# A change to a kernel

A Trainium2 kernel in raw Bass. Each change is traced through the code before it is run; then its result is given, and at the end why.

## The inputs

From the reference program:

~~~python
kernel_name = 'mk_early_fusion_d1_tok_img512_r4_66f2b7'
~~~

The reference program's inputs, by name, type and shape:

~~~text
x: float32 [32, 128, 50, 3]
txt: float32 [32, 128, 128]
L0_tok_W0: float32 [3, 64]
L0_tok_as0: float32 [4, 16]
L0_tok_ad0: float32 [4, 16]
L0_tok_bg0: float32 [64]
L0_tok_R0: float32 [3, 64]
L0_tok_g0: float32 [64]
L0_tok_b0: float32 [64]
L0_tok_W1: float32 [64, 128]
L0_tok_as1: float32 [4, 32]
L0_tok_ad1: float32 [4, 32]
L0_tok_bg1: float32 [128]
L0_tok_R1: float32 [64, 128]
L0_tok_g1: float32 [128]
L0_tok_b1: float32 [128]
L0_tok_W2: float32 [128, 64]
L0_tok_as2: float32 [4, 16]
L0_tok_ad2: float32 [4, 16]
L0_tok_bg2: float32 [64]
L0_tok_R2: float32 [128, 64]
L0_tok_g2: float32 [64]
L0_tok_b2: float32 [64]
L0_tok_fpW: float32 [3200, 128]
L0_tok_fpb: float32 [128]
L0_tok_fng: float32 [128]
L0_tok_fnb: float32 [128]
L0_tok_edge_index: int32 [2, 148]
L0_attn_w_k1: float32 [128, 128]
L0_attn_w_k2: float32 [128, 128]
L0_attn_w_v1: float32 [128, 128]
L0_attn_w_v2: float32 [128, 128]
L0_attn_w_q1: float32 [128, 128]
L0_attn_w_q2: float32 [128, 128]
L0_attn_conv_k_w: float32 [128, 1, 4]
L0_attn_conv_k_b: float32 [128]
L0_attn_conv_v_w: float32 [128, 1, 4]
L0_attn_conv_v_b: float32 [128]
L0_attn_conv_q_w: float32 [128, 1, 4]
L0_attn_conv_q_b: float32 [128]
L0_attn_gate_d_w: float32 [128, 128]
L0_attn_gate_d_b: float32 [128]
L0_attn_gate_lr_w: float32 [128, 128]
L0_attn_gate_lr_b: float32 [128]
L0_attn_gate_m_w: float32 [128, 128]
L0_attn_gate_m_b: float32 [128]
L0_attn_w_out: float32 [128, 128]
L0_attn_mem_w1: float32 [256, 128]
L0_attn_mem_w2: float32 [128, 256]
L0_attn_mom1: float32 [256, 128]
L0_attn_mom2: float32 [128, 256]
L0_ffn_router_w: float32 [8, 128]
L0_ffn_w1: float32 [8, 512, 128]
L0_ffn_b1: float32 [8, 512]
L0_ffn_w2: float32 [8, 128, 512]
L0_ffn_b2: float32 [8, 128]
~~~

## The kernel

This version passes the check below. Parts that the changes do not touch are left out, as marked.

~~~python
import numpy as np
import concourse.bass as bass
from concourse import mybir
from contextlib import ExitStack
G, J, DIN = 4096, 50, 3
HEADS = 4
F0, F1, F2 = 64, 128, 64
P = 128
GH = 2
STEPS = G // (P * GH)
J_EDGES = 2 * (J - 1) + J
CJ = 4
NCH = (J + CJ - 1) // CJ
NCOL = CJ * P
JP = NCH * CJ
JS = 10
AR = 3 * JS * HEADS
NT = [NCH, GH * NCH, NCH]
T0 = [0, NCH, 3 * NCH]
TASKS = 4 * NCH
AGG = TASKS - NCH
TOK = GH * 2 * P
E, FF = 8, 512
MT = FF // P
HID = 256
GROUPS1, GROUPS2 = (J + 1) * 7, (J + 1) * 4
GROUPS = GROUPS1 + GROUPS2
VR = GH * NCH
SR = 8 * NCH
C1S = (NCH + 1) // 2
SR1 = C1S * GH * 8
RR = 3 * VR
NEG = -3.0e38
EPS = 1e-5
def joints(c):
    return min(CJ, J - CJ * c)
def task(l, n):
    return (n // GH, n % GH) if l == 1 else (n, None)
def build(nc, A, out):
    fp32, bf16, i32, u32 = mybir.dt.float32, mybir.dt.bfloat16, mybir.dt.int32, mybir.dt.uint32
    ALU, ACT = mybir.AluOpType, mybir.ActivationFunctionType
    ctx = ExitStack()
    with ctx:
        def sb(name, shape, dt=fp32):
            return ctx.enter_context(nc.sbuf_tensor(name, shape, dt))
        def sem(name):
            return ctx.enter_context(nc.semaphore(name))
        consts = {}
        def const(name):
            consts[name] = sb("c_" + name, list(A[name].shape))[:]
            return consts[name]
# ... lines 52 to 54 left out
        def setup_const(name, dtype=fp32):
            p, n = A[name].shape
            consts[name] = X2f[0:p, setup_at[0]:setup_at[0] + n].bitcast(dtype)
            setup_at[0] += n
            return consts[name]
# ... lines 60 to 73 left out
        VEC = {n: k for k, n in enumerate(["bg1", "bg2", "g0", "b0", "g1", "b1", "g2", "b2",
                                           "cb", "cw0", "cw1", "cw2", "cw3"])}
        FB1 = len(VEC)
        def v(name):
            return vec[:, VEC[name]:VEC[name] + 1]
# ... lines 79 to 86 left out
        bgc = sb("bgc", [P, 2])
        sel1 = sb("sel1b", [AR, JS, P], bf16)
        sel2 = sb("sel2b", [AR, JS, F2], bf16)
        selr1 = sb("selr1b", [RR, GH * NCH, P], bf16)
        selr2 = sb("selr2b", [RR, NCH, P], bf16)
# ... lines 92 to 95 left out
        NS = GH * (JP + 2) * 8
        R = sb("R", [P, 2 * NS + 6 * N4])
        DX = R[:, 0:2 * NCOL].rearrange("p (a n) -> p a n", a=2)
        DR = R[:, 2 * NCOL:6 * NCOL].rearrange("p (g a n) -> p g a n", g=GH, a=2)
        TA = R[:, 6 * NCOL:8 * NCOL].rearrange("p (a n) -> p a n", a=2)
        S = R[:, 0:NS].rearrange("p (a j r) -> p a j r", a=GH, r=8)
# ... lines 102 to 106 left out
        AT = sb("AT", [AR, 2, GH, 2 * CJ * P], bf16)
        NY = GH * NCH * CJ * 16
        y0 = 2 * MT * TOK + 3 * N4
        Y = X2f[:, y0:y0 + NY].rearrange("p (c a j r) -> p c a j r", c=NCH, a=GH, r=16)
        YT = X2f[:, y0 + NY:y0 + NY + NCH * P]
# ... lines 112 to 116 left out
        Td = X1[:, t0 + 12 * J:t0 + 24 * J].rearrange("p (j r) -> p j r", j=J)
        F0b = X1[:, t0 + 24 * J:t0 + 24 * J + 3 * N4].rearrange("p (a n) -> p a n", a=3)
        m0 = y0 + NY + NCH * P
        M0 = X2f[:, m0:m0 + N4]
        Al0 = X2f[:, m0 + N4:m0 + 3 * N4].rearrange("p (a n) -> p a n", a=2)
        HS = [R[:, k * NCOL:(k + 1) * NCOL] for k in (0, 1, 4)]
        TB = sb("TB", [P, NCOL])
        def edge_scores(l):
            at = X2f[:, 2 * MT * TOK:2 * MT * TOK + 3 * N4] if l < 2 else X1[:, 0:3 * N4]
            return at.rearrange("p (k a n) -> p k a n", k=3, a=GH)
        def score_rows(l):
            at = X2f[0:SR1, 0:2 * NCOL] if l < 2 else X1[0:SR, 4 * NCOL:6 * NCOL]
            return at.rearrange("p (g n) -> p g n", g=2)
        SQ = sb("SQ", [P, 2, NCOL])
        EH = J_EDGES // 2
        EN = SQ[0:EH, 1, 0:4]
        HOT_S = SQ[0:EH, 0, 0:2 * J].rearrange("e (t j) -> e t j", t=2)
        HOT_D = SQ[0:EH, 0, 2 * J:2 * J + 2 * JP].rearrange("e (t j) -> e t j", t=2)
        CN = R[:, 2 * NCOL:2 * NCOL + J * JP // 2].bitcast(bf16).rearrange("p (j i) -> p j i", j=J)
# ... lines 136 to 138 left out
        GM, GD, GW, GR = (R[:, g0 + k * N4:g0 + (k + 1) * N4] for k in range(4))
        GK = SQ[:, 0, 2 * P:2 * P + JP]
        XJ = SQ[:, 1, 0:2 * P].rearrange("p (g n) -> p g n", g=GH)
        HG = SQ[:, 0, 0:2 * P].rearrange("p (g n) -> p g n", g=GH)
        GY = X1[:, 0:GH * J * 12].rearrange("p (g j r) -> p g j r", g=GH, r=12)
        GT4 = X1[:, GH * J * 12:GH * J * 12 + J * 12].rearrange("p (j h d) -> p j h d", h=HEADS, d=DIN)
        NVR = CJ * VR
        VW = TA[0:VR, 1, :]
        VB = TA[:, 0, 0:NVR]
        RV = TB[:, 0:NVR]
        RN = DX[:, 0, 0:NVR]
        RG = DX[:, 1, 0:CJ * RR // 2].bitcast(bf16).rearrange("p (q k n) -> p q k n", q=CJ, k=3)
        RP = sb("RP", [RR, NCOL], bf16)
# ... lines 152 to 159 left out
        XT = R[:, 0:TOK]
        Q1, QD, KN, GT = (X1[:, k * NCOL:(k + 1) * NCOL] for k in range(4))
        QC = sb("QC", [P, GH, 3 + 2 * P])
        QS = SQ[:, 0, :]
        MH = TA
        RT = TB[:]
# ... lines 166 to 172 left out
        HD = X2f[:, 0:2 * MT * TOK].rearrange("p (a m t) -> p a m t", a=2, m=MT)
        bank = [ctx.enter_context(nc.psum_tensor(f"bank{i}", [P, NCOL], fp32)) for i in range(8)]
        bD, bV = bank[0], bank[5]
        bA = [[bank[1], bank[2]], [bank[6], bank[7]]]
        bZ = [bank[3], bank[4]]
        c_loaded = sem("c_loaded")
# ... lines 179 to 190 left out
        at_ps = sem("at_ps")
        at_act = sem("at_act")
        at_dve = sem("at_dve")
        y_pad = sem("y_pad")
        y_ok = sem("y_ok")
        yt_ps = sem("yt_ps")
        yt_sb = sem("yt_sb")
        a_ps = sem("a_ps")
# ... lines 199 to 261 left out
        NCONST = len(consts)
        @block.sync
        def _(sp):
# ... lines 265 to 268 left out
            for gh in range(GH):
                sp.dma_start(X0[:, gh, :, :], A["x"][0, gh]).then_inc(x0_in, 16)
            def step(s, chain):
                sp.wait_ge(y_ok, s + 2)
                for gh in range(GH):
                    sp.dma_start(X0[:, gh, :, :], A["x"][s + 1, gh]).then_inc(x0_in, 16)
                sp.wait_ge(ho_ok, s + 1)
                for gh in range(GH):
                    sp.dma_start(Hf[:, 2 * gh + 1, :], A["txt"][s, gh]).then_inc(txt_in, 16)
# ... lines 278 to 286 left out
        def _(pool):
# ... lines 288 to 296 left out
            nc.gpsimd.memset(Y[:].rearrange("p c a j r -> p (c a j r)"), 1.0).then_inc(y_pad, 1)
            def step(s, chain):
                if chain:
                    pool.wait_ge(parts_ok, s * 2 + 1)
                for c in range(NCH) if chain else ():
                    n = joints(c) * P
                    last = min(NCH - 1, (CJ * c + joints(c)) // CJ)
# ... lines 304 to 323 left out
        def _(pe):
# ... lines 325 to 347 left out
            def keep_warm(k, b=bV):
                for _ in range(k):
                    mm(b[:], sel1[:, 0, :], sel1[:, 0:4, :].rearrange("p j f -> p (j f)"), start=True, stop=True)
            def neighbours_any(s, l):
                nt = NT[l]
                ng = (nt + 3) // 4
                def group(jp1, g):
                    gi = s * GROUPS + (0 if l == 1 else GROUPS1) + jp1 * ng + g
                    pe.wait_ge(g_use, gi + 1)
# ... lines 357 to 368 left out
                with pe.Fori(0, J) as jp:
                    pe.wait_ge(g_parts, (s * 2 + (l - 1)) * J + jp + 1)
                    for gh in range(GH):
                        atp = bank[gh][:].bitcast(bf16)
                        for t in range(2):
                            for q in range(CJ):
                                o = (t * CJ + q) * P
                                nc.tensor.transpose(atp[0:AR, o:o + P],
                                                    Pt[:, gh * CJ + q, t, :, :].rearrange("p k n -> p (k n)"), identb[:])
                    pe.wait_ge(g_xj, (s * 2 + (l - 1)) * J + jp + 1)
# ... lines 379 to 386 left out
                    for g in range(ng):
                        group(jp + 1, g)
                        for n in range(4 * g, min(4 * g + 4, nt)):
                            c, gh = task(l, n)
                            cols, o, b = joints(c) * P, (c // JS) * NCOL, bank[2 + n % 4]
                            if l == 1:
                                last = mm(b[:, 0:cols], sel1[:, c % JS, :], AT[:, 0, gh, o:o + cols], start=True, stop=True)
                            else:
                                for h in range(GH):
                                    last = mm(b[64 * h:64 * h + 64, 0:cols], sel2[:, c % JS, :], AT[:, 0, h, o:o + cols],
                                              start=True, stop=True)
                        last.then_inc(g_mm, 1)
            def step(s, chain):
                pe.wait_ge(y_ok, s + 2)
                pe.wait_ge(hid_sb, s * E * MT + 1)
                for b in range(4):
                    for c in range(4 * b, min(4 * b + 4, NCH)):
# ... lines 404 to 406 left out
                for l in range(3):
                    base, a0 = T0[l], T0[l] - NCH
                    if l == 0:
                        pe.wait_ge(yt_sb, s * 4 + 4)
                    else:
                        pe.wait_ge(sr_sb, s * 2 + l)
                        SC = score_rows(l)
                        nr = SR1 if l == 1 else SR
                        for b in range(2):
                            for q in range(CJ):
                                last = nc.tensor.transpose(bank[6 + b][:, q * nr:q * nr + nr], SC[:, b, q * P:q * P + P],
                                                           ident[0:nr, 0:nr])
                        last.then_inc(s_ps, 1)
                    def alpha_parts():
                        pe.wait_ge(exp_ok, s * 3 + l + 1)
                        keep_warm(32)
                        pe.wait_ge(parts_ok, s * 2 + l)
                        for k in range(4):
                            atp = bA[k // 2][k % 2][:].bitcast(bf16)
                            for t in range(2):
                                for q in range(CJ):
                                    src = Pt[:, k * CJ + q, t, :, :].rearrange("p k n -> p (k n)")
                                    o = (t * CJ + q) * P
                                    last = nc.tensor.transpose(atp[0:AR, o:o + P], src, identb[:])
                            last.then_inc(at_ps, 1)
                        pe.wait_ge(at_act, s * 4 + 2 * l)
                        pe.wait_ge(at_dve, s * 4 + 2 * l)
                    def product_d(n):
                        c, gh = task(l, n)
                        k, cols = a0 + n, joints(c) * P
                        o = c * NCOL
                        if k > 0:
                            pe.wait_ge(d_sb, s * AGG + k)
                        if l == 1:
                            pe.wait_ge(dx_ok, s * NCH + c + 1)
                            mm(bD[:, 0:cols], W1[64 * gh:64 * gh + 64, :], DX[64 * gh:64 * gh + 64, c % 2, 0:cols],
                               start=True, stop=True).then_inc(d_ps, 1)
                        else:
                            mm(bD[0:64, 0:cols], W2[:], X2[:, 0, o:o + cols], start=True, stop=True)
                            mm(bD[64:128, 0:cols], W2[:], X2[:, 1, o:o + cols], start=True, stop=True)\
                                .then_inc(d_ps, 1)
                    def spread_alpha(n):
                        c, gh = task(l, n)
                        k, cols = a0 + n, joints(c) * P
                        if k >= 2:
                            pe.wait_ge(t_ok, s * AGG + k)
                        o = (c // JS) * NCOL
                        for sign in range(2):
                            b = bA[k % 2][sign]
                            if l == 1:
                                last = mm(b[:, 0:cols], sel1[:, c % JS, :], AT[:, sign, gh, o:o + cols], start=True, stop=True)
                            else:
                                for g in range(GH):
                                    last = mm(b[64 * g:64 * g + 64, 0:cols], sel2[:, c % JS, :],
                                              AT[:, sign, g, o:o + cols], start=True, stop=True)
                        last.then_inc(a_ps, 1)
                    def own(n):
                        c, gh = task(l, n)
                        k, cols = base + n, joints(c) * P
                        o = c * NCOL
                        z = bZ[k % 2]
                        if k >= 2:
                            pe.wait_ge(zs_ok, s * TASKS + k - 1)
                            pe.wait_ge(sq_ok, s * TASKS + k - 1)
                        if l == 0:
                            for j in range(joints(c)):
# ... lines 473 to 481 left out
                    def plus_neighbours(n):
                        c, gh = task(l, n)
                        k, cols = base + n, joints(c) * P
                        pe.wait_ge(t_ok, s * AGG + k - NCH + 2)
                        mm(bZ[k % 2][:, 0:cols], (C1 if l == 1 else C2)[:], TA[:, (k - NCH) % 2, 0:cols],
                           start=False, stop=True, skip_group_check=(l == 2)).then_inc(z_ps, 1)
                    def variance(n):
                        c, gh = task(l, n)
                        k, cols = base + n, joints(c) * P
                        pe.wait_ge(sq_ok, s * TASKS + k + 1)
                        row = c if gh is None else gh * NCH + c
                        mm(bV[0:VR, 0:cols], (V1 if l == 1 else V2)[:, VR - 1 - row:2 * VR - 1 - row], SQ[:, k % 2, 0:cols],
                           start=(n == 0), stop=(n == NT[l] - 1), skip_group_check=True).then_inc(v_ps, 1)
                    def spread_rstd(n):
                        c, gh = task(l, n)
                        k, cols = base + n, joints(c) * P
                        if n >= 4:
                            pe.wait_ge(u_ok, s * TASKS + k - 3)
                        sel = selr2[:, c, :] if gh is None else selr1[:, gh * NCH + c, :]
                        mm(bA[n % 2][n // 2 % 2][:, 0:cols], sel, RP[:, 0:cols], start=True, stop=True)\
                            .then_inc(r_ps, 1)
                    def scores(n):
# ... lines 504 to 516 left out
                    def projection(n):
                        pe.wait_ge(x_ok, s * TASKS + base + n + 1)
                        for j in range(CJ * n, CJ * n + joints(n)):
                            for gh in range(GH):
                                r = slice(64 * gh, 64 * gh + 64)
                                last = mm(bank[3 + gh][:, 0:P], X1[r, j * P:j * P + P], fpW[r, j * P:j * P + P],
                                          start=(j == 0), stop=(j == J - 1))
                        if n == NCH - 1:
                            last.then_inc(fp_ps, 1)
                    early = 2 if l and chain else 0
                    for n in range(early):
                        own(n)
                    if l == 2 and chain:
                        product_d(0)
                    if l and chain:
                        alpha_parts()
                    elif l:
                        neighbours_any(s, l)
                    for n in range(NT[l] + 2):
                        if l and n < NT[l] and chain:
                            spread_alpha(n)
                            if l == 1:
# ... lines 539 to 616 left out
                def up(e):
                    for m in range(MT):
                        k = e * MT + m
                        if k >= 4:
                            pe.wait_ge(hid_sb, s * E * MT + k - 2)
                        mm(bank[4 + k % 4][:], w1[:, (e * MT + m) * P:(e * MT + m + 1) * P], XT[:], start=True, stop=True)\
                            .then_inc(hid_ps, 1)
                def down(e):
                    pe.wait_ge(hid_sb, s * E * MT + (e + 1) * MT + 1)
                    if e >= 2:
                        pe.wait_ge(acc_ok, s * E + e)
                    for t in range(4):
                        b = bank[e % 2][:, t * P:t * P + P]
                        for m in range(MT):
                            last = mm(b, HD[:, e % 2, m, t * P:t * P + P], w2[:, (e * MT + m) * P:(e * MT + m + 1) * P],
                               start=(m == 0), stop=(m == MT - 1))
                    last.then_inc(eo_ps, 1)
                up(0)
# ... lines 635 to 656 left out
        def _(act):
            A_ = nc.scalar.activation
            act.wait_ge(setup_ps, 1)
            A_(W0bd[:].rearrange("p j f -> p (j f)"), bank[3][:], ACT.Copy)
            A_(sel1[:].rearrange("p j f -> p (j f)"), sel1f[:], ACT.Copy)
            A_(sel2[:].rearrange("p j f -> p (j f)"), sel2f[:], ACT.Copy)
            A_(selr1[:].rearrange("p j f -> p (j f)"), selr1f[:], ACT.Copy)
            A_(selr2[:].rearrange("p j f -> p (j f)"), selr2f[:], ACT.Copy)
            A_(identb[:], ident[:], ACT.Copy).then_inc(setup_sb, 1)
            def softmax_any(s, l):
                for again in range(2):
                    with act.Fori(0, J) as jp:
                        if l == 1 and again:
                            A_(XJ[:, 0, :], X1[:, bass.ds(jp * P, P)], ACT.Copy).then_inc(g_xj, 1)
                        if l == 2 and again:
                            A_(XJ, X2[:, :, bass.ds(jp * P, P)], ACT.Copy).then_inc(g_xj, 1)
                        act.wait_ge(ge_in, ((s * 3 + l) * 2 + again) * J + jp + 1)
                        A_(GW, GW, ACT.Exp).then_inc(ge_out, 1)
                        if l and again:
                            act.wait_ge(g_tp, (s * 2 + (l - 1)) * J + jp + 1)
                            for gh in range(GH):
                                A_(AT[:, 0, gh, :], bank[gh][0:AR, :].bitcast(bf16), ACT.Copy)
                            if l == 1:
                                A_(HG[:, 0, :], bank[6][:, 0:P], ACT.Copy)
                                A_(HG[:, 1, :], bank[7][:, 0:P], ACT.Copy).then_inc(g_at, 1)
                            else:
                                A_(HG[:, 0, :], bank[6][:, 0:P], ACT.Copy).then_inc(g_at, 1)
            def numerators(s, l, F):
                act.wait_ge(f_ok, s * 3 + l + 1)
                A_(F[:].rearrange("p k n -> p (k n)"), F[:].rearrange("p k n -> p (k n)"), ACT.Exp).then_inc(exp_ok, 1)
            def step(s, chain):
                for l in range(3):
                    base, a0 = T0[l], T0[l] - NCH
                    if l:
                        act.wait_ge(sr_ps, s * 2 + l)
                        SC = score_rows(l)
                        nr = SR1 if l == 1 else SR
                        A_(SC[:, 0, :], bank[3][0:nr, :], ACT.Copy)
                        A_(SC[:, 1, :], bank[4][0:nr, :], ACT.Copy).then_inc(sr_sb, 1)
                        act.wait_ge(s_ps, s * 2 + l)
                        for gh in range(GH):
                            if l == 2:
                                last = A_(S[:, gh, 1:JP + 1, :].rearrange("p (c q) r -> p q c r", q=CJ),
                                          bank[6 + gh][:, 0:CJ * SR].rearrange("p (q c r) -> p q c r", q=CJ, r=8), ACT.Copy)
                            else:
                                for b, chunks in ((0, C1S), (1, NCH - C1S)):
                                    j0 = 1 + CJ * C1S * b
                                    t = bank[6 + b][:, 0:CJ * SR1].rearrange("p (q c g r) -> p q c g r", q=CJ, c=C1S, g=GH)
                                    last = A_(S[:, gh, j0:j0 + CJ * chunks, :].rearrange("p (c q) r -> p q c r", q=CJ),
                                              t[:, :, 0:chunks, gh, :], ACT.Copy)
                        last.then_inc(s_sb, 1)
                    if l and not chain:
                        softmax_any(s, l)
                    if l and chain:
                        numerators(s, l, Fb)
                        for k in range(2):
                            act.wait_ge(at_ps, s * 8 + 4 * (l - 1) + k + 1)
                            A_(AT[:, 0, k, :], bA[0][k][0:AR, :].bitcast(bf16), ACT.Copy).then_inc(at_act, 1)
                    if l == 0:
                        for b in range(4):
                            act.wait_ge(yt_ps, s * 4 + b + 1)
                            n = min(4, NCH - 4 * b) * P
                            A_(YT[:, 4 * b * P:4 * b * P + n], bank[4 + b][:, 0:n], ACT.Copy).then_inc(yt_sb, 1)
                    def take_d(n):
                        c, gh = task(l, n)
                        k, cols = a0 + n, joints(c) * P
                        act.wait_ge(d_ps, s * AGG + k + 2)
                        if l == 1:
                            if n >= 2:
                                act.wait_ge(t_ok, s * AGG + k)
                            A_(DR[:, gh, c % 2, 0:cols], bD[:, 0:cols], ACT.Copy).then_inc(d_sb, 1)
                        else:
                            if n >= 3:
                                act.wait_ge(t_ok, s * AGG + k - 1)
                            A_(HS[c % 3][:, 0:cols], bD[:, 0:cols], ACT.Copy).then_inc(d_sb, 1)
                    def square(n):
                        c, gh = task(l, n)
                        k, cols = base + n, joints(c) * P
                        act.wait_ge(z_ps, s * TASKS + k + 1)
                        if k >= 2:
                            act.wait_ge(v_ps, s * TASKS + k - 1)
                        bias = bgc[:, l - 1:l] if l else 0.0
                        o = c * NCOL
                        dst = X2[:, gh, o:o + cols] if l == 1 else X1[:, o:o + cols]
                        A_(dst, bZ[k % 2][:, 0:cols], ACT.Identity, bias=bias).then_inc(zs_ok, 1)
                        A_(SQ[:, k % 2, 0:cols], bZ[k % 2][:, 0:cols], ACT.Square, bias=bias).then_inc(sq_ok, 1)
                    def gelu(n):
                        c, gh = task(l, n)
                        k, cols = base + n, joints(c) * P
                        o = c * NCOL
                        act.wait_ge(u_ok, s * TASKS + k + 1)
                        dst = X2[:, gh, o:o + cols] if l == 1 else X1[:, o:o + cols]
                        A_(dst, dst, ACT.Gelu, bias=v(f"b{l}"), scale=v(f"g{l}"))\
                            .then_inc(x_ok, 1)
                    if l == 2 and chain:
                        take_d(0)
                    for n in range(NT[l] + 1):
                        if l == 1 and n < NT[l] and chain:
                            take_d(n)
                        if l == 2 and n + 1 < NT[l] and chain:
                            take_d(n + 1)
                        if 1 <= n <= NT[l]:
                            square(n - 1)
                    act.wait_ge(v_ps, s * TASKS + base + NT[l])
                    A_(VW, bV[0:VR, :], ACT.Copy).then_inc(vw_sb, 1)
                    A_(carrier[:, 2:3], mhalf[:], ACT.Gelu)
                    act.wait_ge(rg_ps, s * 3 + l + 1)
                    A_(RP[:], bank[0][0:RR, 0:NCOL // 2].bitcast(bf16), ACT.Copy).then_inc(rp_ok, 1)
                    for n in range(NT[l]):
                        gelu(n)
                act.wait_ge(xt_ps, s * 2 + 1)
                A_(XT[:], bank[1][:], ACT.Copy).then_inc(xt_sb, 1)
                act.wait_ge(q1_ps, s + 1)
                A_(Q1, bank[2][:], ACT.Silu).then_inc(q1_sb, 1)
                act.wait_ge(q2_ps, s + 1)
                A_(QC[:, :, 3:], bank[3][:].rearrange("p (b t) -> p b t", b=GH), ACT.Copy).then_inc(q2_sb, 1)
                act.wait_ge(cv_ok, s + 1)
                A_(QD, QD, ACT.Silu, bias=v("cb")).then_inc(cs_self, 1)
                act.wait_ge(cs_self, s + 1)
                A_(QS, QD, ACT.Square).then_inc(cs_ok, 1)
                for m in range(2):
                    act.wait_ge(mh_ps, s * 2 + m + 1)
                    A_(MH[:, m, :], bank[6 - m][:], ACT.Silu).then_inc(mh_sb, 1)
                act.wait_ge(rt_ps, s + 1)
                A_(RT[:], bank[7][:], ACT.Copy).then_inc(rt_sb, 1)
                if chain:
                    numerators(s + 1, 0, F0b)
                act.wait_ge(xt_ps, s * 2 + 2)
                A_(XT[:], bank[1][:], ACT.Copy).then_inc(xt_sb, 1)
                act.wait_ge(lgm_ok, s + 1)
                A_(LG[:].rearrange("p t e -> p (t e)"), LG[:].rearrange("p t e -> p (t e)"), ACT.Exp)\
                    .then_inc(rexp_ok, 1)
                for k in range(E * MT):
                    e, m = k // MT, k % MT
                    if k == 2 * MT:
                        act.wait_ge(gt_ps, s + 1)
                        A_(GT[0:E, :], bank[3][0:E, :], ACT.Copy).then_inc(gt_sb, 1)
                    act.wait_ge(hid_ps, s * E * MT + k + 1)
                    if e >= 2 and m == 0:
                        act.wait_ge(eo_ps, s * E + e)
                    A_(HD[:, e % 2, m, :], bank[4 + k % 4][:], ACT.Gelu,
                       bias=vec[:, FB1 + k:FB1 + k + 1]).then_inc(hid_sb, 1)
                act.wait_ge(acc_ok, s * E + E + 1)
                for gh in range(GH):
                    act.dma_start(out[s, gh].rearrange("h p d -> p h d"), Ho[:, 2 * gh:2 * gh + 2, :])\
                        .then_inc(stored, 16)
                if not chain:
                    softmax_any(s + 1, 0)
            act.wait_ge(flag_ok, 1)
            graph = act.value_load(flag[0:1, 0:1])
            with act.If(graph == 0):
                numerators(0, 0, F0b)
                with act.Fori(0, STEPS) as s:
                    step(s, True)
            with act.If(graph != 0):
                softmax_any(0, 0)
# ... lines 813 to 816 left out
        def _(dve):
            TT, TS, STT = nc.vector.tensor_tensor, nc.vector.tensor_scalar, nc.vector.scalar_tensor_tensor
            LINKS_ANY = 133
            LINKS_FIRST, LINKS_FIRST_ANY = 25, 9
            LINKS = 225
# ... lines 822 to 834 left out
            for t in range(2):
                TS(HOT_S[:, t, :], iota[0:EH, 0:J], EN[:, t:t + 1], None, ALU.is_equal)
                last = TS(HOT_D[:, t, :], iota[0:EH, :], EN[:, 2 + t:3 + t], None, ALU.is_equal)
            last.then_inc(hot_ok, 1)
            dve.wait_ge(cn_ps, 1)
# ... lines 840 to 851 left out
            def step(s, chain, warm_up=False):
                per_step, first = (LINKS, LINKS_FIRST) if chain else (LINKS_ANY, LINKS_FIRST_ANY)
                links[0] = 0 if warm_up else first
                def link(ins):
                    links[0] += 1
                    ins.then_inc(dve_link, 1)
                    dve.wait_ge(dve_link, s * per_step + links[0])
                def write_y(gh, heads12):
                    for c0, c1 in ((0, NCH - 1), (NCH - 1, NCH)):
                        a, b = CJ * c0, min(CJ * c1, J)
                        w4 = (b - a) // (c1 - c0)
                        for r0, src in ((0, heads12[:, a:b, :]), (12, X0[:, gh, a:b, :])):
                            n = src.shape[2]
                            last = nc.vector.tensor_copy(Y[:, c0:c1, gh, 0:w4, r0:r0 + n],
                                                         src.rearrange("p (c j) r -> p c j r", j=w4))
                    return last
                def sets(fn, rows16, *tensors):
                    for t, (m0, m1) in enumerate(((0, JS), (JS, NCH))):
                        last = fn(lambda k: Pt[:, 0:rows16, t, k, 0:(m1 - m0) * 4],
                                  *(x.rearrange("p (q n) -> p q n", n=NCH * 4)[:, :, m0 * 4:m1 * 4] for x in tensors))
                    return last
# ... lines 873 to 888 left out
                def exponents_chain(l, Fb, Mx):
                    ef = edge_scores(l).rearrange("p k a n -> p (k a n)")
                    ff = Fb[:].rearrange("p k n -> p (k n)")
                    link(STT(ff, ef, 0.2, ef, ALU.mult, ALU.max))
                    link(TT(Mx[:], Fb[:, 0, :], Fb[:, 1, :], ALU.max))
                    link(TT(Mx[:], Mx[:], Fb[:, 2, :], ALU.max))
                    TT(Fb[:], Fb[:], Mx[:].unsqueeze(1).to_broadcast([P, 3, N4]), ALU.subtract).then_inc(f_ok, 1)
                def alphas_chain(t, l, Fb, Mx, Al):
                    dve.wait_ge(exp_ok, t * 3 + l + 1)
                    link(TT(Mx[:], Fb[:, 0, :], Fb[:, 1, :], ALU.add))
                    link(TT(Mx[:], Mx[:], Fb[:, 2, :], ALU.add))
                    link(nc.vector.reciprocal(Mx[:], Mx[:]))
                    link(TT(Al[:], Fb[:, 1:3, :], Mx[:].unsqueeze(1).to_broadcast([P, 2, N4]), ALU.mult))
                def attend_chain(l):
                    edges_chain(l, S)
                    exponents_chain(l, Fb, Mx)
                    alphas_chain(s, l, Fb, Mx, Al)
                    alf, ref = Al.rearrange("p s n -> p (s n)"), Res.rearrange("p s n -> p (s n)")
                    link(sets(lambda part, al, re: nc.vector.tensor_copy(part(0), al), 16, alf, ref))
                    link(sets(lambda part, al, re: TT(re, al, part(0), ALU.subtract), 16, alf, ref))
                    link(sets(lambda part, al, re: nc.vector.tensor_copy(part(1), re), 16, alf, ref))
                    sets(lambda part, al, re: TT(part(2), re, part(1), ALU.subtract), 16, alf, ref).then_inc(parts_ok, 1)
                    for k in range(2):
                        dve.wait_ge(at_ps, s * 8 + 4 * (l - 1) + k + 3)
                        nc.vector.tensor_copy(AT[:, 1, k, :], bA[1][k][0:AR, :].bitcast(bf16))\
                            .then_inc(at_dve, 1)
                def scores_0(gh):
                    sg, s2 = S0[:, gh, 1:J + 1, :], S2[:, gh, 1:J + 1, :]
                    for d in range(DIN):
                        xd = X0[:, gh, :, d:d + 1].to_broadcast([P, J, 8])
                        ad = A0b[:, d:d + 1, :].to_broadcast([P, J, 8])
                        if d == 0:
                            TT(sg, xd, ad, ALU.mult)
                        else:
                            link(TT(s2, xd, ad, ALU.mult))
                            link(TT(sg, sg, s2, ALU.add))
                def pad_scores(S):
                    nc.vector.memset(S[:, :, 0, :], 0.0)
                    link(nc.vector.memset(S[:, :, J + 1:, :], 0.0))
                def coordinates_0(gh):
                    def al(k):
                        o = gh * JP * HEADS
                        return Al0[:, k, o:o + J * HEADS].rearrange("p (j h) -> p j h", h=4)\
                            .unsqueeze(3).to_broadcast([P, J, HEADS, DIN])
                    def heads(a):
                        return a.unsqueeze(2).to_broadcast([P, J, HEADS, DIN])
                    def t4(t):
                        return t[:].rearrange("p j (h d) -> p j h d", h=HEADS)
# ... lines 937 to 940 left out
                    return write_y(gh, Tc)
                def attend_0(t, part):
                    if part == 0:
                        dve.wait_ge(x0_in, t * 32 + 32)
                        scores_0(0)
                    elif part == 1:
                        scores_0(1)
                        nc.vector.tensor_tensor(dX0[:, :, 1:J, :].rearrange("p a j d -> p a (j d)"),
                                                X0[:, :, 1:J, :].rearrange("p a j d -> p a (j d)"),
                                                X0[:, :, 0:J - 1, :].rearrange("p a j d -> p a (j d)"), ALU.subtract)
                        pad_scores(S0)
                    elif not chain:
                        if part == 2:
                            attend_any(t, 0)
                    elif part == 2:
                        edges_chain(0, S0)
                    elif part == 3:
                        exponents_chain(0, F0b, M0)
                    elif part == 4:
                        alphas_chain(t, 0, F0b, M0, Al0)
                    elif part == 5:
                        dve.wait_ge(y_pad, t + 1)
                        link(coordinates_0(0))
                    else:
                        coordinates_0(1).then_inc(y_ok, 1)
                def attend_any(s, l):
                    Sl = S if l else S0
                    def per_gh(x, gh):
                        x = x[:, gh * JP * HEADS:(gh + 1) * JP * HEADS]
                        if l == 0:
                            return x.rearrange("p (j h) -> p j h", h=4)
                        return x.rearrange("p (q m h) -> p q m h", q=CJ, h=4)
                    def order(x):
                        if l == 0:
                            return x
                        return x.rearrange("p (m q) h -> p q m h", q=CJ)
                    def every_joint(x):
                        if l == 0:
                            return x.unsqueeze(1).to_broadcast([P, JP, 4])
                        return x.unsqueeze(1).unsqueeze(1).to_broadcast([P, CJ, NCH, 4])
                    def counts(jp):
                        return order(CN[:, jp, :].unsqueeze(2).to_broadcast([P, JP, 4]))
                    def scores(jp):
                        for gh in range(GH):
                            TT(per_gh(GW, gh), every_joint(Sl[:, gh, jp + 1, 0:4]), order(Sl[:, gh, 1:JP + 1, 4:8]), ALU.add)
                        TS(GK, CN[:, jp, :], 0.0, NEG, ALU.is_equal, ALU.mult)
                        dve.drain()
                        STT(GW, GW, 0.2, GW, ALU.mult, ALU.max)
                        dve.drain()
                        for gh in range(GH):
                            TT(per_gh(GW, gh), per_gh(GW, gh), order(GK.unsqueeze(2).to_broadcast([P, JP, 4])), ALU.add)
                        dve.drain()
                    def numerators(jp, again):
                        scores(jp)
                        TT(GW, GW, GM, ALU.subtract).then_inc(ge_in, 1)
                        dve.wait_ge(ge_out, ((s * 3 + l) * 2 + again) * J + jp + 1)
                        for gh in range(GH):
                            TT(per_gh(GW, gh), per_gh(GW, gh), counts(jp), ALU.mult)
                        dve.drain()
# ... lines 1000 to 1006 left out
                    with dve.Fori(0, J) as jp:
                        numerators(jp, 0)
                        TT(GD, GD, GW, ALU.add)
                        dve.drain()
                    TS(GD, GD, 0.5, None, ALU.max)
                    dve.drain()
                    nc.vector.reciprocal(GD, GD)
                    dve.drain()
                    if l == 0:
                        nc.vector.memset(GY.rearrange("p g j r -> p (g j r)"), 0.0)
                        dve.drain()
                        with dve.Fori(0, J) as jp:
                            numerators(jp, 1)
                            TT(GW, GW, GD, ALU.mult)
                            dve.drain()
# ... lines 1022 to 1035 left out
                    def group(jp1, g, fn):
                        gi = s * GROUPS + (0 if l == 1 else GROUPS1) + jp1 * ng + g
                        dve.wait_ge(g_mm, gi + 1)
                        for n in range(4 * g, min(4 * g + 4, nt)):
                            c, gh = task(l, n)
                            cols, o = joints(c) * P, c * NCOL
                            dst = X2[:, gh, o:o + cols] if l == 1 else X1[:, o:o + cols]
                            last = fn(dst, bank[2 + n % 4][:, 0:cols], gh or 0, joints(c))
                        last.then_inc(g_use, 1)
                    for g in range(ng):
                        group(0, g, lambda dst, src, gh, k: TS(dst, src, -1.0, None, ALU.mult))
                    def add_source(dst, src, gh, k):
                        h = HG[:, gh, :].unsqueeze(1).to_broadcast([P, k, P])
                        TT(TB[:, 0:k * P].rearrange("p (j g) -> p j g", j=k), src.rearrange("p (j g) -> p j g", j=k), h, ALU.mult)
                        dve.drain()
                        last = TT(dst, dst, TB[:, 0:k * P], ALU.add)
                        dve.drain()
                        return last
                    with dve.Fori(0, J) as jp:
                        numerators(jp, 1)
                        TT(GW, GW, GD, ALU.mult)
                        dve.drain()
# ... lines 1058 to 1065 left out
                        for g in range(ng):
                            group(jp + 1, g, add_source)
                def newton(y, v, t, done=None):
                    link(STT(t, y, -0.5, v, ALU.mult, ALU.mult))
                    link(TT(t, t, y, ALU.mult))
                    ins = STT(y, t, 1.5, y, ALU.add, ALU.mult)
                    if done is None:
                        link(ins)
                    else:
                        ins.then_inc(done, 1)
                def rsqrt(y, v, t, done=None):
                    link(TS(t.bitcast(i32), v.bitcast(i32), 1, None, ALU.logical_shift_right))
                    link(TS(y.bitcast(i32), t.bitcast(i32), -1.0, float(0x5f3759df), ALU.mult, ALU.add))
                    for k in range(3):
                        newton(y, v, t, done if k == 2 else None)
                if warm_up:
                    for part in range(7):
                        attend_0(s, part)
                    assert links[0] == first, links[0]
                    return
                for l in range(3):
                    base, a0 = T0[l], T0[l] - NCH
                    if l:
                        dve.wait_ge(s_sb, s * 2 + l)
                        pad_scores(S)
                        if chain:
                            attend_chain(l)
                        else:
                            attend_any(s, l)
                    def neighbours(n):
                        c, gh = task(l, n)
                        k, cols = a0 + n, joints(c) * P
                        slot = gh or 0
                        if not chain:
                            if k >= 2:
                                dve.wait_ge(z_ps, s * TASKS + NCH + k - 1)
# ... lines 1102 to 1119 left out
                        dve.wait_ge(t_ok, s * AGG + k + 1)
                        ap, am = bA[k % 2]
                        ta = TA[:, k % 2, :]
                        TT(ta[:, 0:cols], ap[:, 0:cols], DR[:, slot, c % 2, 0:cols], ALU.mult)
# ... lines 1124 to 1129 left out
                    def normalise(n):
                        c, gh = task(l, n)
                        k, cols = base + n, joints(c) * P
                        o = c * NCOL
                        dve.wait_ge(r_ps, s * TASKS + k + 1)
                        dst = X2[:, gh, o:o + cols] if l == 1 else X1[:, o:o + cols]
                        TT(dst, dst, bA[n % 2][n // 2 % 2][:, 0:cols], ALU.mult).then_inc(u_ok, 1)
                    if l:
                        for n in range(NT[l]):
                            neighbours(n)
                    dve.wait_ge(vt_ps, s * 3 + l + 1)
                    link(TS(VB, bank[0][:, 0:NVR], EPS, None, ALU.add))
                    rsqrt(RV, VB, RN)
                    vp, rp = (x.rearrange("p (q n) -> p q n", q=CJ) for x in (VB, RV))
# ... lines 1144 to 1150 left out
                def stats(srcs):
                    n = len(srcs)
                    for t, src in enumerate(srcs):
                        last = nc.vector.bn_stats(st[:, t, :], src)
                    link(last)
                    nc.vector.memset(carrier[:, 1:2], 0.0)
                    for t in range(n):
                        last = nc.vector.bn_aggr(mv[:, t, :], st[:, t, :])
                    link(last)
                    link(TS(rv[:, 0:n], mv[:, 0:n, 1], EPS, None, ALU.add))
                    rsqrt(rs[:, 0:n], rv[:, 0:n], rt[:, 0:n])
                dve.wait_ge(fp_ps, s + 1)
                pose = Hf[:].rearrange("p (g h) d -> p g h d", g=GH)[:, :, 0, :]
                def row(k):
                    return rows[:, k * P:k * P + P].unsqueeze(1).to_broadcast([P, GH, P])
# ... lines 1166 to 1179 left out
                last.then_inc(h_ok, 1)
                if chain:
                    attend_0(s + 1, 0)
                    attend_0(s + 1, 1)
                dve.wait_ge(q2_sb, s + 1)
                qd = QD.rearrange("p (b t) -> p b t", b=GH)
                link(TS(qd, QC[:, :, 3:3 + 2 * P], v("cw3"), None, ALU.mult))
                for k in range(3):
                    ins = STT(qd, QC[:, :, k:k + 2 * P], v(f"cw{k}"), qd, ALU.mult, ALU.add)
                    if k < 2:
                        link(ins)
                ins.then_inc(cv_ok, 1)
                dve.wait_ge(ss_ps, s + 1)
                link(TS(rv[:], bank[4][:, 0:4], 1e-24, None, ALU.max))
                rsqrt(rs[:], rv[:], rt[:], nr_ok)
                dve.wait_ge(nb_ps, s + 1)
                TT(KN, QD, bank[5][:], ALU.mult).then_inc(kn_ok, 1)
                if chain:
                    attend_0(s + 1, 2)
                    attend_0(s + 1, 3)
                dve.wait_ge(o_ps, s + 1)
                dve.wait_ge(stored, s * 32 + 1)
                hof, hff = Ho[:].rearrange("p t d -> p (t d)"), Hf[:].rearrange("p t d -> p (t d)")
                link(TT(hof, bank[0][:], hff, ALU.add))
                stats([Ho[:, t, :] for t in range(4)])
                for t in range(4):
                    last = TS(Xn[:, t, :], Ho[:, t, :], mv[:, t, 0:1], rs[:, t:t + 1], ALU.subtract, ALU.mult)
                last.then_inc(ho_ok, 1)
                dve.wait_ge(lg_ps, s + 1)
                lg3 = bank[2][:, 0:32].rearrange("p (t e) -> p t e", t=4)
                link(nc.vector.tensor_reduce(mx4[:], lg3, mybir.AxisListType.X, ALU.max))
                m3 = mx4[:].unsqueeze(2).to_broadcast([P, 4, 8])
                TT(LG[:], lg3, m3, ALU.subtract).then_inc(lgm_ok, 1)
                dve.wait_ge(rexp_ok, s + 1)
                link(nc.vector.tensor_reduce(den4[:], LG[:], mybir.AxisListType.X, ALU.add))
                link(nc.vector.reciprocal(den4[:], den4[:]))
                link(TT(PB[:], LG[:], den4[:].unsqueeze(2).to_broadcast([P, 4, 8]), ALU.mult))
                nc.vector.memset(carrier[:, 1:2], 0.0)
                for t in range(4):
                    last = nc.vector.max(top[:, t, :], PB[:, t, :])
                link(last)
                nc.vector.memset(carrier[:, 1:2], 0.0)
                for t in range(4):
                    last = nc.vector.max_index(tix[:, t, :], top[:, t, :], PB[:, t, :])
                link(last)
                link(nc.vector.tensor_copy(tif[:], tix[:]))
                link(TT(mx4[:], top[:, :, 0], top[:, :, 1], ALU.add))
                link(TS(mx4[:], mx4[:], 1e-9, None, ALU.add))
                link(nc.vector.reciprocal(mx4[:], mx4[:]))
                link(TT(gw[:], top[:, :, 0:2], mx4[:].unsqueeze(2).to_broadcast([P, 4, 2]), ALU.mult))
                i3 = iota8[:].rearrange("p (t e) -> p t e", t=4)
                for k in range(2):
                    g = gate if k == 0 else gtmp
                    link(TT(g[:], i3, tif[:, :, k:k + 1].to_broadcast([P, 4, 8]), ALU.is_equal))
                    link(TT(g[:], g[:], gw[:, :, k:k + 1].to_broadcast([P, 4, 8]), ALU.mult))
                TT(gate[:], gate[:], gtmp[:], ALU.add).then_inc(gate_ok, 1)
                dve.wait_ge(gate_ok, s + 1)
                dve.wait_ge(bo_ps, s + 1)
                link(TT(hof, bank[2][:], hof, ALU.add))
                for e in range(E):
                    dve.wait_ge(eo_ps, s * E + e + 2)
                    if e:
                        dve.wait_ge(acc_ok, s * E + e + 1)
                    for t in range(4):
                        last = STT(Ho[:, t, :], bank[e % 2][:, t * P:t * P + P], gate[:, t, e:e + 1], Ho[:, t, :],
                                   ALU.mult, ALU.add)
                    last.then_inc(acc_ok, 1)
                    if chain and e < 3:
                        attend_0(s + 1, 4 + e)
                if not chain:
                    for part in range(7):
                        attend_0(s + 1, part)
                assert links[0] == per_step + first, links[0]
            dve.wait_ge(flag_ok, 1)
            graph = dve.value_load(flag[0:1, 0:1])
# ... lines 1255 to 1262 left out
def _layout(i):
# ... lines 1264 to 1272 left out
    def blocks(s, d):
        h, c = s.shape
        r = np.zeros((h, c, 2, h), f)
        for k in range(h):
            r[k, :, 0, k] = s[k]
            r[k, :, 1, k] = d[k]
        return r.reshape(h * c, 2 * h)
    def twice(x, axis=0):
        return np.concatenate([x, x], axis)
# ... lines 1282 to 1294 left out
    o["edges"] = t["edge_index"].reshape(2, 2, J_EDGES // 2).transpose(2, 0, 1).reshape(J_EDGES // 2, 4)
    o["iota"] = np.broadcast_to(np.arange(JP, dtype=f)[None], (P, JP))
    apart = np.arange(J)[:, None] - np.arange(JP)[None]
    chain = ((abs(apart) <= 1) & (np.arange(JP) < J)[None]).astype(f)
    o["chain"] = np.broadcast_to(chain.reshape(1, J * JP), (P, J * JP))
    o["W1T"], o["R1T"], o["W1"] = twice(t["W1"].T, 1), twice(t["R1"].T, 1), twice(t["W1"])
    o["W2T"], o["R2T"], o["W2"] = t["W2"].T, t["R2"].T, t["W2"]
    def centre(k):
        return np.eye(k, dtype=f) - f(1.0 / k)
    def twin(x):
        z = np.zeros_like(x)
        return np.block([[x, z], [z, x]])
# ... lines 1307 to 1320 left out
    for name, width in (("sel1", F1), ("sel2", F2)):
        s = np.zeros((3, JS, HEADS, JS, HEADS, width // HEADS), f)
        for j in range(JS):
            for h in range(HEADS):
                s[:, j, h, j, h, :] = 1.0
        o[name] = s.reshape(AR, JS * width)
    cols = [t["bg1"], twice(t["bg2"]), twice(t["g0"]), twice(t["b0"]), t["g1"], t["b1"], twice(t["g2"]), twice(t["b2"]),
            m["conv_q_b"]] + [m["conv_q_w"][:, 0, k] for k in range(4)]
    o["vec"] = np.concatenate([np.stack(cols, 1), n["b1"].reshape(E * MT, P).T], 1)
    o["rows"] = np.broadcast_to(np.concatenate([t["fpb"], t["fng"], t["fnb"]])[None], (P, 3 * P))
    o["fpW"] = twice(t["fpW"].reshape(J, F2, P).transpose(1, 0, 2).reshape(F2, J * P))
    o["wq1"], o["wq2"], o["wout"] = m["w_q1"].T, m["w_q2"].T, m["w_out"].T
# ... lines 1333 to 1335 left out
    o["w1"] = n["w1"].transpose(2, 0, 1).reshape(P, E * FF)
    o["w2"] = n["w2"].transpose(2, 0, 1).reshape(MT, P, E, P).transpose(1, 2, 0, 3).reshape(P, E * FF)
    o["b2"] = n["b2"]
    o["iota8"] = np.broadcast_to(np.tile(np.arange(8, dtype=f), 4)[None], (P, 32))
    return {k: np.ascontiguousarray(x) for k, x in o.items()}
def kernel(**inputs):
# ... lines 1342 to 1346 left out
    for name, a in laid.items():
        arrays[f"in_{name}"] = a
        aps[name] = nc.dram_tensor(f"in_{name}", a.shape, mybir.dt.from_np(a.dtype), kind="ExternalInput").ap()
    out = nc.dram_tensor("out_0", (STEPS, GH, 2, P, P), mybir.dt.float32, kind="ExternalOutput").ap()
# ... lines 1351 to 1354 left out
~~~

## The check

Each version is built for the chip and then run in the instruction-level simulator with its race detector on. The run must end, and the outputs must be finite and agree with the reference within bounds. A version can fail by a data race, a semaphore race, a deadlock, NaN or inf, wrong values, a read of memory that it has not written, or a refusal by the build. The simulator fills memory that was never written with NaN and refuses most reads of bytes that still belong to an earlier tile. The race detector takes semaphore waits and drains, with what follows from them, as order. Queue order serves between TensorE's matmuls and transposes, except in the row-tile case below; on another engine it does not order a compute instruction's write after an earlier compute instruction's read, whatever the distance. It also counts as data races, when nothing orders them, two engines on one PSUM bank and 32-partition quadrant, reads included; two matmuls from different row tiles of one tiling mode into one bank and quadrant; and two Pool instructions in which different Q7 cores both read or both write the same 16 partitions, the cores being counted from each operand's start partition. A wait on an engine's compute instruction covers its earlier compute instructions. Most reads of SBUF or PSUM bytes last written under another tensor's name are refused, padding included.

## Change 1, to the kernel above

~~~diff
--- before.py
+++ after.py
@@ -422,15 +422,13 @@
                         keep_warm(32)
                         pe.wait_ge(parts_ok, s * 2 + l)
                         for k in range(4):
-                            atp = bA[k // 2][k % 2][:].bitcast(bf16)
+                            atp = bA[k % 2][k // 2][:].bitcast(bf16)
                             for t in range(2):
                                 for q in range(CJ):
                                     src = Pt[:, k * CJ + q, t, :, :].rearrange("p k n -> p (k n)")
                                     o = (t * CJ + q) * P
                                     last = nc.tensor.transpose(atp[0:AR, o:o + P], src, identb[:])
                             last.then_inc(at_ps, 1)
-                        pe.wait_ge(at_act, s * 4 + 2 * l)
-                        pe.wait_ge(at_dve, s * 4 + 2 * l)
                     def product_d(n):
                         c, gh = task(l, n)
                         k, cols = a0 + n, joints(c) * P
@@ -451,6 +449,10 @@
                         if k >= 2:
                             pe.wait_ge(t_ok, s * AGG + k)
                         o = (c // JS) * NCOL
+                        if n <= (gh or 0):
+                            tiles = 2 if gh is None else gh + 1
+                            pe.wait_ge(at_act, s * 4 + 2 * l - 2 + tiles)
+                            pe.wait_ge(at_dve, s * 4 + 2 * l - 2 + tiles)
                         for sign in range(2):
                             b = bA[k % 2][sign]
                             if l == 1:
@@ -711,7 +713,7 @@
                         numerators(s, l, Fb)
                         for k in range(2):
                             act.wait_ge(at_ps, s * 8 + 4 * (l - 1) + k + 1)
-                            A_(AT[:, 0, k, :], bA[0][k][0:AR, :].bitcast(bf16), ACT.Copy).then_inc(at_act, 1)
+                            A_(AT[:, 0, k, :], bA[k][0][0:AR, :].bitcast(bf16), ACT.Copy).then_inc(at_act, 1)
                     if l == 0:
                         for b in range(4):
                             act.wait_ge(yt_ps, s * 4 + b + 1)
@@ -779,8 +781,6 @@
                     A_(MH[:, m, :], bank[6 - m][:], ACT.Silu).then_inc(mh_sb, 1)
                 act.wait_ge(rt_ps, s + 1)
                 A_(RT[:], bank[7][:], ACT.Copy).then_inc(rt_sb, 1)
-                if chain:
-                    numerators(s + 1, 0, F0b)
                 act.wait_ge(xt_ps, s * 2 + 2)
                 A_(XT[:], bank[1][:], ACT.Copy).then_inc(xt_sb, 1)
                 act.wait_ge(lgm_ok, s + 1)
@@ -791,6 +791,8 @@
                     if k == 2 * MT:
                         act.wait_ge(gt_ps, s + 1)
                         A_(GT[0:E, :], bank[3][0:E, :], ACT.Copy).then_inc(gt_sb, 1)
+                    if k == 2 * MT + 2 and chain:
+                        numerators(s + 1, 0, F0b)
                     act.wait_ge(hid_ps, s * E * MT + k + 1)
                     if e >= 2 and m == 0:
                         act.wait_ge(eo_ps, s * E + e)
@@ -910,7 +912,7 @@
                     sets(lambda part, al, re: TT(part(2), re, part(1), ALU.subtract), 16, alf, ref).then_inc(parts_ok, 1)
                     for k in range(2):
                         dve.wait_ge(at_ps, s * 8 + 4 * (l - 1) + k + 3)
-                        nc.vector.tensor_copy(AT[:, 1, k, :], bA[1][k][0:AR, :].bitcast(bf16))\
+                        nc.vector.tensor_copy(AT[:, 1, k, :], bA[k][1][0:AR, :].bitcast(bf16))\
                             .then_inc(at_dve, 1)
                 def scores_0(gh):
                     sg, s2 = S0[:, gh, 1:J + 1, :], S2[:, gh, 1:J + 1, :]
@@ -1196,7 +1198,6 @@
                 TT(KN, QD, bank[5][:], ALU.mult).then_inc(kn_ok, 1)
                 if chain:
                     attend_0(s + 1, 2)
-                    attend_0(s + 1, 3)
                 dve.wait_ge(o_ps, s + 1)
                 dve.wait_ge(stored, s * 32 + 1)
                 hof, hff = Ho[:].rearrange("p t d -> p (t d)"), Hf[:].rearrange("p t d -> p (t d)")
@@ -1233,6 +1234,8 @@
                     link(TT(g[:], i3, tif[:, :, k:k + 1].to_broadcast([P, 4, 8]), ALU.is_equal))
                     link(TT(g[:], g[:], gw[:, :, k:k + 1].to_broadcast([P, 4, 8]), ALU.mult))
                 TT(gate[:], gate[:], gtmp[:], ALU.add).then_inc(gate_ok, 1)
+                if chain:
+                    attend_0(s + 1, 3)
                 dve.wait_ge(gate_ok, s + 1)
                 dve.wait_ge(bo_ps, s + 1)
                 link(TT(hof, bank[2][:], hof, ALU.add))
~~~

### Trace

1. The diff, hunk by hunk.
 - `alpha_parts` (PE): transpose tile k goes to `bA[k % 2][k // 2]` instead of `bA[k // 2][k % 2]`. The two closing waits on `at_act` and `at_dve` go.
 - `spread_alpha` (PE): waits on `at_act` and `at_dve` are added under `n <= (gh or 0)`.
 - ACT copy of `AT[:, 0, k]`: source `bA[0][k]` becomes `bA[k][0]`.
 - ACT: `numerators(s + 1, 0, F0b)` moves from after the `RT` copy to the hidden loop at k = 2*MT+2 = 10.
 - DVE copy of `AT[:, 1, k]`: source `bA[1][k]` becomes `bA[k][1]`.
 - DVE: `attend_0(s + 1, 3)` moves from after `kn_ok` to after the `gate_ok` increment.

2. Do writers and readers of the transpose tiles agree? `bA = [[bank1, bank2], [bank6, bank7]]`. PE now writes k=0 to bank1, k=1 to bank6, k=2 to bank2 and k=3 to bank7. Tile k holds Pt rows 4k to 4k+3, so k=0,1 are sign 0 of gh 0,1 and k=2,3 are sign 1. ACT takes bank1 at `at_ps` base+1 and bank6 at base+2. DVE takes bank2 at base+3 and bank7 at base+4. Each count is the one raised by the tile being read, and each goes to its old AT slot. Values agree.

3. Can PE write one of these banks while another engine reads it? The four banks are distinct, so a transpose into bank6 beside the ACT copy of bank1 does not collide. All four were already written behind the same waits, `exp_ok` and `parts_ok`, so writing bank6 second rather than third needs nothing further. The earlier S copies from banks 6 and 7 precede ACT's exp in the chain through `s_sb` and `f_ok`.

4. The new waits, l = 1. a0 = T0[1] - NCH = 0.
 - n=0: gh=0, condition 0<=0, tiles=1, so both waits are for 4s+1. That covers the ACT copy from bank1 and the DVE copy from bank2. The matmuls write `bA[0]` = bank1, bank2 and read `AT[:, 0, 0]`, `AT[:, 1, 0]`: exactly those tiles.
 - n=1: gh=1, 1<=1, tiles=2, waits for 4s+2. It writes bank6 and bank7 and reads the gh=1 slots, all covered.
 - n=2: gh=0, no wait, already covered. The same holds at n=13 and n=25.

5. l = 2. a0 = 39 - 13 = 26, so n=0 has k=26 and uses `bA[0]`. gh is None, tiles=2, and the wait is 4s-2+4+2 = 4s+4. ACT and DVE each increment twice per layer, four times per step, so 4s+4 means both layer-2 copies are done. From n=1 no wait is needed. These semaphores each have one incrementing engine, in its own order, so the intermediate value 4s+1 does not give a wait two possible increments.

6. Did anything between `alpha_parts` and these waits use the removed ones? The loop that follows starts each trip with `spread_alpha(n)`, so at n=0 it is the first thing after. Between n=0 and n=1 of layer 1, the rest of the loop body is partly left out. Of the printed helpers, `product_d` uses bank0, `own` bank3/4 and `variance` bank5; none of these three touches bank6 or bank7. Bank0's old readers precede `exp_ok` and `parts_ok`. ACT's `take_d(0)` writes DR, which overlays part of R; DVE's last reads of `Res` there come before `parts_ok`, on which PE waited before raising that `d_ps`.

7. Is AT rewritten too early in the next layer? ACT and DVE wait for `at_ps` of the new transposes. PE issues those after its previous `spread_alpha` matmuls, and the Trainium skill's TensorE page says matmuls complete in program order. Closed.

8. Moved `numerators`: can it deadlock? ACT at k=10 waits for `f_ok` >= 3(s+1)+1. DVE raises it in part 3, after `gate_ok` and before its waits on `bo_ps` and `eo_ps`. Reaching the gate needs `rexp_ok`, which ACT raises before the hidden loop. Part 3 itself waits only on its own links.

9. The other direction: DVE after e=0 runs part 4 and waits for `exp_ok`. ACT must finish k=0..9. k=8 needs `gt_ps`, fed by `gate_ok`, and `eo_ps` >= 8s+2. The printed DVE wait for expert 0 is also 8s+2, so this is down(0). hid_ps for k=8,9 comes from up(2), which waits only for `hid_sb` 6 and 7 above 32s. down(0) and down(1) have no `acc_ok` wait; down(2) waits for 8s+2, raised by expert 0 before part 4. Could DVE's `bo_ps` wait block? If it depends on GT, ACT makes that copy at k=8, before k=10. The PE order of up and down is left out, but no printed wait closes a cycle.

10. Do the buffers survive the later part 3? Edge scores sit at X2f columns 4096 to 4096+3*416 = 5344. HD is 0..4095 and Y starts at 5344, so the GELU writes for k=0..9 and Pool's memset of Y miss them. M0 starts at 5344+1664+1664 = 8672. F0b and M0 are now live over a subset of their old interval, part 3 to part 4, so no new writer can meet them. XT, LG and RT are elsewhere or not used by part 3.

11. Did ACT's early `f_ok` wait order anything else? It put ACT after DVE's part 2. ACT's later wait on `lgm_ok` still does so before any HD write. The second XT copy waits for `xt_ps` 2s+2, raised by PE after its earlier reads of XT.

12. Link counts. Part 3 has three links and they only move within the step. Every `link` waits for its own running number, the total stays 225 and the closing assertion holds. M0 and F0b are reused in part 4 after `exp_ok`, which follows `f_ok`. The prelude still runs all seven parts in order, and ACT's `numerators(0, 0, F0b)` is unchanged; the last step's extra exp still has its `f_ok`.

13. Weighing. No fault was found. The riskiest new access is `spread_alpha(0)` in layer 1 overwriting bank1 and bank2 while the gh=1 tiles are still being copied. It is closed by the 4s+1 waits on `at_act` and `at_dve` together with the remap that leaves gh=1 in bank6 and bank7. The remaining risk lies in the left-out PE lines. The forecast is a pass.

Verdict before the run: it passes the check (chance of passing: 90 in 100).

### Result

The version passed the check.

## Why change 1 passed

A near version failed with a data race:

~~~text
PsumBankConflict: PSUM bank conflict (core 0): PE WRITE(bank2) and the earlier Activation READ(bank2) both use PSUM bank 2, partitions 0-31, and nothing orders them: the earlier instruction is Activation instruction #62 and engine PE is only synchronized with Activation instructions through #61.
Prior Instruction I-4195 : ACT Activation wait:S[at_ps]>=R[Activation_tmp_4192] out=[dt.bfloat16@AT_set+1024:[[4096, 120], [1, 1024]]] in=[dt.bfloat16@bank2_set:[[1024, 120], [1, 1024]], 0, 1, 0] func=ActivationFunctionType.Copy  update:S[at_act]++1
[cut]
~~~

From that version to this one:

~~~diff
--- before.py
+++ after.py
@@ -423,5 +423,5 @@
                         pe.wait_ge(parts_ok, s * 2 + l)
                         for k in range(4):
-                            atp = bA[k // 2][k % 2][:].bitcast(bf16)
+                            atp = bA[k % 2][k // 2][:].bitcast(bf16)
                             for t in range(2):
                                 for q in range(CJ):
@@ -714,5 +714,5 @@
                         for k in range(2):
                             act.wait_ge(at_ps, s * 8 + 4 * (l - 1) + k + 1)
-                            A_(AT[:, 0, k, :], bA[0][k][0:AR, :].bitcast(bf16), ACT.Copy).then_inc(at_act, 1)
+                            A_(AT[:, 0, k, :], bA[k][0][0:AR, :].bitcast(bf16), ACT.Copy).then_inc(at_act, 1)
                     if l == 0:
                         for b in range(4):
@@ -913,5 +913,5 @@
                     for k in range(2):
                         dve.wait_ge(at_ps, s * 8 + 4 * (l - 1) + k + 3)
-                        nc.vector.tensor_copy(AT[:, 1, k, :], bA[1][k][0:AR, :].bitcast(bf16))\
+                        nc.vector.tensor_copy(AT[:, 1, k, :], bA[k][1][0:AR, :].bitcast(bf16))\
                             .then_inc(at_dve, 1)
                 def scores_0(gh):
~~~

The riskiest access is `spread_alpha(0)` in layer 1. `bA` is [[bank1, bank2], [bank6, bank7]], so the call writes bank1 and bank2. Its added waits ask only for 4s+1 on `at_act` and `at_dve`, one copy from each engine.

This version stages with `bA[k % 2][k // 2]`: the gh=0 tiles are in bank1 (ACT's first copy) and bank2 (DVE's first copy), while gh=1 is in bank6 and bank7. The count 4s+1 therefore covers both banks written and both AT slots read. `spread_alpha(1)` writes bank6 and bank7 after 4s+2. In layer 2 the wait is 4s+4, both copies of each engine.

The near version staged with `bA[k // 2][k % 2]`, so ACT's second copy read `bA[0][1]`, bank2. Its message shows this: I-4195 reads bank2 into `AT_set+1024`, the gh=1 slot, as Activation #62, while PE is synchronized only through #61. The next PE write to bank2 is very likely the sign 1 matmul of `spread_alpha(0)`; the message does not print the PE instruction.

The deciding rule is the skill's PSUM page: two engines on one bank and quadrant must be ordered, reads included. The check states the same. In the starting kernel the pair of waits for `s * 4 + 2 * l` at the end of `alpha_parts` protected even the old placement.

The trace in hindsight. The forecast was right. Steps 2 and 4 decided it: step 2 maps the tiles to banks 1, 6, 2, 7, and step 4 matches the 4s+1 wait to exactly the banks written and the AT slots read. Step 13 names the same access, and the near version's message bears it out. Steps 6, 9 and 11 rested partly on left-out PE lines: the rest of the layer loop, the order of `up` and `down`, and where `xt_ps` is raised. The pass settles for the simulator that the later `numerators` and `attend_0(s + 1, 3)` neither deadlock nor race; it settles nothing about the chip.

To carry over. When one full wait before a loop is split into smaller per-task waits, check for each task not only that the data it reads is covered, but that every PSUM bank it overwrites has been drained by the copies that the smaller count covers.
